# A change to a kernel

A Trainium2 kernel in raw Bass. Each change is traced through the code before it is run; then its result is given, and at the end why.

## The inputs

From the reference program:

~~~python
kernel_name = 'mk_early_fusion_d1_tok_img768_r4_c45caa'
~~~

The reference program's inputs, by name, type and shape:

~~~text
x: float32 [8, 3, 96, 96]
txt: float32 [8, 128, 192]
L0_tok_W_lin: float32 [192, 768]
L0_tok_b_lin: float32 [192]
L0_attn_w_qkv: float32 [576, 192]
L0_attn_b_qkv: float32 [576]
L0_attn_w_proj: float32 [192, 192]
L0_attn_b_proj: float32 [192]
L0_ffn_switch_w: float32 [192, 8]
L0_ffn_switch_b: float32 [8]
L0_ffn_w1: float32 [8, 192, 768]
L0_ffn_b1: float32 [8, 768]
L0_ffn_w2: float32 [8, 768, 192]
L0_ffn_b2: float32 [8, 192]
~~~

## The kernel

This version passes the check below. Parts that the changes do not touch are left out, as marked.

~~~python
import concourse.bass as bass
from concourse import mybir
from contextlib import ExitStack
B, CH, IMG, PATCH = 8, 3, 96, 16
D = 192
NIMG = (IMG // PATCH) ** 2
NTXT = 128
N = NIMG + NTXT
TOK = B * N
P = 128
T = -(-TOK // P)
LAST = TOK - (T - 1) * P
PD = CH * PATCH * PATCH
KC = PD // P
H, HD = 12, 16
HG, HQ = 3, 4
DC = D // 2
QKV = 3 * D
EXP, F = 8, 768
CAP = int(1.25 * TOK / EXP)
SLOTS = CAP + CAP % 2
SD = D + 2
NOBODY = 1e6
HALF = SLOTS // 2
FC = F // P
KR = N - P
EB = 3
ET = -(-B // EB)
EPS = 1.1920928955078125e-07
LNEPS = 1e-5
# ... lines 31 to 38 stand in the diff
    return P * t // N
def batches(t):
    return (P * t + rows(t) - 1) // N - first_batch(t) + 1
def pieces(b, lo, hi):
# ... lines 43 to 49 left out
C_ID, C_PAR, C_SEL, C_LOW, C_BSEL, C_EXP = 0, P, P + TOK, P + TOK + HG * N, 2 * P + TOK + HG * N, 2 * P + TOK + HG * N + 2 * T
C_TOK = C_EXP + T * EXP
C_END = C_TOK + T
def fusion_kernel(nc, x, wlin, blin, txt, wqkv, bqkv, bproj, sww, swb, w1, b1, w2, b2, consts, out):
    f32, bf16, i16, u16, u32 = (mybir.dt.float32, mybir.dt.bfloat16, mybir.dt.int16, mybir.dt.uint16,
# ... lines 55 to 57 left out
    AX = mybir.AxisListType
    ctx = ExitStack()
    with ctx:
        def sb(name, shape, dt=f32):
            return ctx.enter_context(nc.sbuf_tensor(name, shape, dt))[:]
# ... lines 63 to 67 left out
        slots = dram("slots", (EXP * SLOTS, SD), f32)
# ... lines 69 to 71 left out
        ident = cst[:, C_ID:C_ID + P]
# ... lines 73 to 77 left out
        ident_b = sb("ident_b", [P, P], bf16)
        sel_b = sb("sel_b", [P, HG * N], bf16)
        h = sb("h", [P, T, D])
        xT = sb("xT", [DC, 2, TOK])
        wprojT = sb("wprojT", [DC, 2, D], bf16)
        proj_scale = sb("proj_scale", [P, D])
        bproj_b = sb("bproj_b", [P, D])
        swb_b = sb("swb_b", [P, EXP])
# ... lines 86 to 92 stand in the diff
        std = sb("std", [P, T])
        rstd = sb("rstd", [P, T])
        ymax = sb("ymax", [P, T])
        ymin = sb("ymin", [P, T])
        rmax = sb("rmax", [P, T * H])
        gcol = sb("gcol", [P, 2])
        gred = sb("gred", [P, 2])
        sc = sb("sc", [P, 64])
        S = sb("S", [P, 2, H])
        lg = sb("lg", [P, 6, T, EXP])
        onehot = sb("onehot", [P, T, EXP], bf16)
        rt = sb("rt", [P, 8, T])
        slot = sb("slot", [P, T], u32)
        whose = sb("whose", [HALF, EXP, 2], u32)
        empty = sb("empty", [HALF, 16, SD])
        ones = sb("ones", [1, P])
        w1_a = sb("w1_a", [DC, HE, 2, F])
        w2_a = sb("w2_a", [P, HE, FC, D])
        def cutter(name, words):
            whole, at = sb(name, [P, words]), [0]
            def cut(n, dt=f32):
                if n is None:
                    at[0] = 0
                    return None
                assert at[0] + n <= words, (name, at, n)
                v = whole[:, at[0]:at[0] + n]
                at[0] += n
                return v if dt == f32 else v.bitcast(dt)
            return cut
        cut = cutter("attn", 3 * HG * TOK // 2 + 2 * B * D // 2 + T * P // 2)
# ... lines 123 to 129 left out
        G = cut(T * TOK // 2, bf16).rearrange("p (t n) -> p t n", n=TOK)
        cut(None)
        xeT = cut(2 * 2 * SLOTS).rearrange("p (k c n) -> p k c n", k=2, c=2)
        hT = cut(2 * FC * SLOTS).rearrange("p (k f n) -> p k f n", k=2, f=FC)
        oe = cut(2 * 2 * D).rearrange("p (k a d) -> p k a d", k=2, a=2)
        NB2 = EXP - HE
        cut = cutter("region", 18432)
        xn = cut(T * D).rearrange("p (t d) -> p t d", d=D)
        y = cut(T * QKV).rearrange("p (t c) -> p t c", c=QKV)
        yint = cut(T * QKV // 2, i16).rearrange("p (t c) -> p t c", c=QKV)
        emb_w = cut(KC * D).rearrange("p (c e) -> p c e", e=D)
        blin_b = cut(D)
        emb = cut(ET * D).rearrange("p (t e) -> p t e", e=D)
# ... lines 143 to 145 left out
        wqkvT = cut(2 * QKV).rearrange("p (c o) -> p c o", c=2)[0:DC]
        qk2 = y.rearrange("p t c -> p (t c)")[:, 0:T * 2 * D].bitcast(bf16).rearrange("p (t k c) -> p t k c", t=T, k=2 * HG)
        cut(None)
        bufs = {}
        for k in range(2):
            for n, words, dt in (("m", UW // 2, i16), ("q", UW // 2, i16), ("r", UW // 2, i16), ("pw", UW // 2, i16),
                                 ("x", UW // 2, u16), ("w", UW, f32), ("e", UW, f32)):
# ... lines 153 to 158 stand in the diff
        cut(None)
# ... lines 160 to 166 stand in the diff
        obuf_w = cut(T * D)
        obuf = obuf_w.rearrange("p (t d) -> p t d", d=D)
        cut(None)
        nm = cut(T * H)
# ... lines 171 to 173 left out
        parts = [cut(T * H // 2, bf16) for _ in range(3)]
        nb_parts = cut(T * P // 2, bf16).rearrange("p (t c) -> p t c", c=P)
        cut = cutter("xf", T * SD)
        xs = cut(T * SD).rearrange("p (t d) -> p t d", d=SD)
        xf = xs[:, :, 0:D]
        cut(None)
        oint = cut(T * D // 2, i16).rearrange("p (t d) -> p t d", d=D)
        obf = cut(T * D // 2, bf16).rearrange("p (t d) -> p t d", d=D)
        tie = probsT.rearrange("p u n -> p (u n)")[:, 0:TOK]
        wst = sb("wst", [DC, 8, 8])
        wproj_n = sb("wproj_n", [DC, 2, D], bf16)
        ps = ctx.enter_context(nc.psum_tensor("ps", [P, 8 * 512], f32))
        def bank(k, n=1):
            return ps[:, 512 * k:512 * (k + n)]
        def bankb(k, n=1):
            return ps[:, 512 * k:512 * (k + n)].bitcast(bf16)
        def w1_of(e):
# ... lines 191 to 198 stand in the diff
        s = {n: sem(n) for n in names}
        block = ctx.enter_context(nc.Block())
        text = [(b, pc) for b in range(B) for pc in pieces(b, NIMG, N)]
        image = [(b // EB, NIMG * (b % EB) + pc[2], pc) for b in range(B) for pc in pieces(b, 0, NIMG)]
# ... lines 203 to 205 left out
        def _(sp):
            def load(dst, src, what):
                sp.dma_start(dst, src).then_inc(s[what], 16)
            load(patches, x, "emb_in")
            load(emb_w, wlin, "emb_in")
            load(blin_b[0:1], blin.partition_broadcast(1), "emb_in")
            load(cst[:, :], consts, "cst_in")
            load(bqkv_b, bqkv.partition_broadcast(P), "bias_in")
            load(bproj_b[:, :], bproj.partition_broadcast(P), "bias_in")
            load(swb_b[:, :], swb.partition_broadcast(P), "bias_in")
            load(sww_s[:, :, :], sww, "bias_in")
# ... lines 217 to 232 stand in the diff
            sp.wait_ge(s["v_out"], 32)
            vb = v_dram.rearrange("(b n) c -> n b c", n=N)
            load(vmain.rearrange("p b u d -> p b (u d)"), vb[0:P], "v_in")
            sp.wait_ge(s["v_zero"], 2)
            for b in range(B):
                for g in range(HG):
                    load(vrest[KR * g:KR * (g + 1), b, :, HD * g:HD * (g + 1)],
                         vb[P:N, b, :].rearrange("n (j g d) -> n j g d", j=HQ, g=HG)[:, :, g, :], "v_in")
            sp.wait_ge(s["p_ok"], 2 * T)
            sp.wait_ge(s["inv_ok"], T)
# ... lines 243 to 254 stand in the diff
            pool.memset(ones, 1.0).then_inc(s["pool_zero"], 1)
            pool.memset(y[:, T - 1, :], 0.0).then_inc(s["pool_zero"], 1)
            pool.memset(lg, 0.0).then_inc(s["pool_zero"], 1)
            pool.memset(onehot, 0.0).then_inc(s["pool_zero"], 1)
            pool.memset(rmax, 0.0).then_inc(s["pool_zero"], 1)
            pool.memset(empty, 0.0).then_inc(s["pool_made"], 1)
            pool.wait_ge(s["pool_made"], 1)
            pool.memset(empty[:, :, D:D + 1], NOBODY).then_inc(s["pool_zero"], 1)
            pool.memset(vrest, 0.0).then_inc(s["v_zero"], 1)
# ... lines 264 to 274 stand in the diff
                pool.tensor_scalar(bufs["pw", k][:, 0:n], q, -128.0, 127.0 * 128.0, ALU.mult, ALU.add).then_inc(s["pw_ok"], 1)
            for t in range(T):
                R = rows(t)
                pool.wait_ge(s["y2_ok"], t + 1)
                pool.tensor_tensor(obuf[0:R, t, :], obuf[0:R, t, :], bproj_b[0:R, :], ALU.add).then_inc(s["y2_sum"], 1)
            pool.wait_ge(s["zeroed"], 16)
            pool.wait_ge(s["slot_ok"], 1)
            pool.wait_ge(s["xf_ok"], T + 2)
            for t in range(T):
                pool.indirect_dma_start(out=slots, out_offset=bass.IndirectOffsetOnAxis(ap=slot[0:rows(t), t:t + 1], axis=0),
                                        in_=xs[0:rows(t), t, :], in_offset=None, bounds_check=EXP * SLOTS - 1,
                                        oob_is_err=False).then_inc(s["scat"], 16)
            pool.wait_ge(s["stored"], 16 * T)
            pool.wait_ge(s["whose_ok"], 1)
            for e in range(EXP):
                pool.wait_ge(s["oe_ok"], 2 * (e + 1))
                for a in range(2):
                    pool.indirect_dma_start(out=out, out_offset=bass.IndirectOffsetOnAxis(ap=whose[0:HALF, e, a:a + 1], axis=0),
                                            in_=oe[0:HALF, e % 2, a, :], in_offset=None, bounds_check=TOK - 1, oob_is_err=False,
                                            compute_op=ALU.add).then_inc(s[("oe_out0", "oe_out1")[e % 2]], 16)
            pool.wait_ge(s["oe_out0"], 16 * EXP)
            pool.wait_ge(s["oe_out1"], 16 * EXP)
# ... lines 297 to 312 left out
        def _(pe):
            mm = nc.tensor.matmul
            tr = nc.tensor.transpose
            pe.wait_ge(s["emb_in"], 48)
            for j in range(ET):
                n = min(EB, B - EB * j) * NIMG
                if j == 0:
                    pe.wait_ge(s["pool_zero"], 2)
# ... lines 321 to 324 left out
                last.then_inc(s["emb_mm"], 1)
            pe.wait_ge(s["wdeq_ok"], 1)
            pe.wait_ge(s["cst_in"], 16)
# ... lines 328 to 331 left out
            last.then_inc(s["wT_mm"], 1)
            pe.wait_ge(s["wproj_ok"], 1)
# ... lines 334 to 341 left out
            last.then_inc(s["wT_mm"], 1)
            pe.wait_ge(s["wT_ok"], 3)
            def turn(t, src, ready, banks=(0, 1)):
# ... lines 345 to 348 left out
                last.then_inc(s["xnT_mm"], 1)
            def qkv(t):
                R = rows(t)
                pe.wait_ge(s["xT_ok"], t + 1)
                if t >= 3:
                    pe.wait_ge(s["y_ok"], t - 2)
# ... lines 355 to 358 left out
                last.then_inc(s["qkv_mm"], 1)
            for t in range(T + 1):
                if t < T:
                    if t >= 2:
                        pe.wait_ge(s["xT_ok"], t - 1)
# ... lines 364 to 366 left out
            def global_stat(n):
                pe.wait_ge(s["g_col"], n)
                for a in range(2):
                    last = tr(bank(7)[:, P * a:P * (a + 1)], gcol[:, a:a + 1].to_broadcast([P, P]), ident)
                last.then_inc(s["g_T"], 1)
# ... lines 372 to 378 stand in the diff
                    for g in range(HG):
                        last = tr(bankb(2 * k + t % 2)[:, P * g:P * g + R], qk2[0:R, t, HG * k + g, :], ident_b[0:R, 0:R])
                    last.then_inc(s[name], 1)
            for t in range(T):
                R = rows(t)
                pe.wait_ge(s["pair_ok"], 1 if t < TQ - 1 else 2)
# ... lines 385 to 398 left out
            def scores(t):
                if t >= 1:
                    pe.wait_ge(s["m_ok"], t)
# ... lines 402 to 424 left out
            def attend(t):
                b, nb_, R = first_batch(t), batches(t), rows(t)
                pe.wait_ge(s["pT_ok"], t + 1)
                if t == 0:
                    pe.wait_ge(s["v_in"], 16 * (1 + HG * B))
                if t >= 2:
                    pe.wait_ge(s["o_ok"], t - 1)
# ... lines 432 to 473 left out
            for t in range(T + 1):
                if t < T:
                    pe.wait_ge(s["xT_ok"], T + max(t - 3, 0))
                    turn(t, xf, ("xf_ok", t + 1), (0, 1, 3, 4))
                if t >= 1:
                    u, R = t - 1, rows(t - 1)
                    pe.wait_ge(s["xT_ok"], T + u + 1)
                    for c in range(2):
                        last = mm(bank(2)[0:R, EXP * u:EXP * (u + 1)], xT[:, c, P * u:P * u + R], sww_s[:, c, :],
                                  start=(c == 0), stop=(c == 1))
            last.then_inc(s["lg_mm"], 1)
            pe.wait_ge(s["p_col"], 1)
            for t in range(T):
                R = rows(t)
                last = tr(bank(3, 3)[:, P * t:P * t + R], rt[0:R, 2, t:t + 1].to_broadcast([R, P]), ident[0:R, 0:R])
            last.then_inc(s["prow_mm"], 1)
            for t in range(T):
# ... lines 491 to 508 stand in the diff
                    for a in range(2):
# ... lines 510 to 520 stand in the diff
                    for c in range(2):
                        last = mm(bank(2 + 3 * (e % 2) + f // 2)[:, SLOTS * (f % 2):SLOTS * (f % 2 + 1)],
                                  w1_of(e)[:, c, P * f:P * (f + 1)], xeT[0:DC, e % 2, c, :], start=(c == 0), stop=(c == 1))
                    if f % 2:
                        last.then_inc(s["h_mm"], 1)
# ... lines 526 to 543 stand in the diff
            A = nc.scalar.activation
            act.dma_start(wall, wqkv).then_inc(s["w_in"], 16)
            for j in range(ET):
# ... lines 547 to 556 stand in the diff
                  bank(3 + 2 * c, 2).rearrange("p (a o) -> p a o", a=2)[0:DC, :, 0:QKV // 2], ACT.Copy).then_inc(s["wT_ok"], 1)
# ... lines 558 to 572 stand in the diff
                lo = P * t
                for b in range(first_batch(t), first_batch(t) + batches(t)):
                    hi = min(N * (b + 1), P * t + rows(t))
                    last = A(kT[:, :, lo:hi],
                             bankb(2 + t % 2)[:, 0:HG * P].rearrange("p (g n) -> p g n", g=HG)[:, :, lo - P * t:hi - P * t],
# ... lines 578 to 583 stand in the diff
            def distance(t):
                act.wait_ge(s["s_mm"], t + 1)
                if t == 0:
                    act.wait_ge(s["v_out"], 32)
                if t >= 2:
                    act.wait_ge(s["r_ok"], t - 1)
                m = bufs["m", t % 2][:, 0:units(t) * N]
                if t < T - 1:
                    m = m.rearrange("p (a c) -> p a c", a=4)
                A(m, scores_view(t, 0), ACT.Relu, scale=sc[:, 20:21]).then_inc(s["m_ok"], 1)
            def square(t):
# ... lines 595 to 600 left out
                A(bufs["w", t % 2][:, 0:n], bufs["r", t % 2][:, 0:n], ACT.Square, bias=sc[:, 27:28]).then_inc(s["w_ok"], 1)
            def invert(t):
                act.wait_ge(s["e_ok"], t + 1)
                e = bufs["e", t % 2][:, 0:units(t) * N]
                A(e, e, ACT.Ln).then_inc(s["act_order"], 1)
                act.wait_ge(s["act_order"], t + 1)
                A(e, e, ACT.Exp, scale=-1.0).then_inc(s["inv_ok"], 1)
            def keep_probs(t):
# ... lines 609 to 613 left out
                A(probsT[0:HG * KR, H:H + k, :].rearrange("p u n -> p (u n)"),
                  bankb(4, 2)[0:HG * KR, P * H:P * (H + k)], ACT.Copy).then_inc(s["pT_ok"], 1)
            def first_of_out(t):
                R = rows(t)
                act.wait_ge(s["o_mm"], t + 1)
                A(obuf[0:R, t, :], bank(6 + t % 2)[0:R, 0:D], ACT.Copy, scale=batch_sel[0:R, t, 0:1]).then_inc(s["o_first"], 1)
# ... lines 620 to 631 left out
                    invert(i - 1)
            for t in range(T):
                R = rows(t)
# ... lines 635 to 650 stand in the diff
                        act.wait_ge(s["h_mm"], 3 * e + f // 2 + 1)
                        if e >= 2:
                            act.wait_ge(s["oe_mm"], e - 1)
                    last = A(hT[:, e % 2, f, :], bank(2 + 3 * (e % 2) + f // 2)[:, SLOTS * (f % 2):SLOTS * (f % 2 + 1)],
# ... lines 655 to 658 left out
        def _(dve):
            v = nc.vector
            made = {n: 0 for n in names}
            def done(ins, what="dve_order"):
                made[what] += 1
                ins.then_inc(s[what], 1)
                dve.wait_ge(s[what], made[what])
            dve.wait_ge(s["w_in"], 16)
# ... lines 667 to 676 left out
            for o in range(8):
                v.tensor_scalar(wdeq[:, o, :], wall[:, o, :], wst[:, o, 3:4], MAGIC, ALU.mult, ALU.add).then_inc(s["dve_order"], 1)
                made["dve_order"] += 1
            dve.wait_ge(s["dve_order"], made["dve_order"])
            for o in range(6):
                v.tensor_scalar(wdeq[:, o, :], wdeq[:, o, :], MAGIC, wst[:, o, 4:5], ALU.subtract, ALU.min).then_inc(s["dve_order"], 1)
# ... lines 683 to 685 left out
            last.then_inc(s["wproj_ok"], 1)
            dve.wait_ge(s["dve_order"], made["dve_order"])
            for o in range(6):
                last2 = v.tensor_scalar(wdeq[:, o, :], wdeq[:, o, :], wst[:, o, 2:3], None, ALU.mult)
            last2.then_inc(s["wdeq_ok"], 1)
# ... lines 691 to 718 stand in the diff
                                     bank(2 + 2 * (t % 3), 2).rearrange("p (a c) -> p a c", a=2)[0:R, :, 0:QKV // 2],
                                     bqkv_b[0:R].rearrange("p (a c) -> p a c", a=2), ALU.add), "y_ok")
# ... lines 721 to 728 stand in the diff
                dve.wait_ge(s["g_T"], made["g_T"])
                done(v.tensor_reduce(gred, bank(7)[:, 0:2 * P].rearrange("p (a n) -> p a n", a=2), AX.X, ALU.max))
                scale, ratio, top, inverse = (sc[:, at + k:at + k + 1] for k in range(4))
                done(v.tensor_scalar(gred, gred, 0.0, None, ALU.max))
                done(v.tensor_tensor(scale, gred[:, 0:1], gred[:, 1:2], ALU.add))
                done(v.tensor_scalar(scale, scale, 1.0 / 255.0 if kappa is None else kappa255, EPS, ALU.mult, ALU.max))
                if kappa is None:
                    done(v.reciprocal(ratio, scale))
                else:
                    done(v.reciprocal(inverse, scale))
                    done(v.tensor_scalar(ratio, inverse, kappa, None, ALU.mult))
                done(v.scalar_tensor_tensor(top, gred[:, 1:2], -1.0, ratio, ALU.mult, ALU.mult))
# ... lines 741 to 751 stand in the diff
                v.tensor_tensor(qT[:, :, P * t:P * t + R],
                                bankb(t % 2)[:, 0:HG * P].rearrange("p (g n) -> p g n", g=HG)[:, :, 0:R],
                                parity[:, P * t:P * t + R].unsqueeze(1).to_broadcast([P, HG, R]), ALU.mult).then_inc(s["q_ok"], 1)
                if t == TQ - 1 or t == T - 1:
                    b0, b1 = (0, PB) if t == TQ - 1 else (PB, B - 1)
                    dve.wait_ge(s["k_ok"], t + 1)
                    v.tensor_tensor(kpair[:, :, b0 * N:b1 * N], kT[:, :, b0 * N:b1 * N], kT[:, :, (b0 + 1) * N:(b1 + 1) * N],
                                    ALU.add).then_inc(s["pair_ok"], 1)
            sy = sc[:, 0:1]
# ... lines 761 to 763 left out
            for t in range(T):
# ... lines 765 to 769 left out
                v.tensor_reduce(ymin[:, t:t + 1], view, AX.XY if t < T - 1 else AX.X, ALU.min).then_inc(s["s0_read"], 1)
            dve.wait_ge(s["s0_read"], T)
            quantiser(4, rmax, ymin, sc[:, 8:9], sc[:, 9:10])
            dve.wait_ge(s["v_zero"], 2)
            done(v.tensor_scalar(nm, rmax, sc[:, 5:6], MAGIC, ALU.mult, ALU.add))
            v.tensor_scalar(sc[:, 20:21], sc[:, 5:6], -1.0, None, ALU.mult).then_inc(s["dve_order"], 1)
# ... lines 776 to 779 left out
            part = [nb_parts.rearrange("p t (j c) -> p t j c", j=HQ)[:, :, :, k:k + 7:3] for k in range(3)]
# ... lines 781 to 796 left out
            done(v.tensor_scalar(sc[:, 21:22], sc[:, 15:16], -1.0, None, ALU.mult))
            done(v.reciprocal(sc[:, 22:23], sc[:, 21:22]))
            done(v.tensor_scalar(sc[:, 23:24], sc[:, 22:23], 0.5, -0.5, ALU.mult, ALU.add))
            done(v.tensor_scalar(sc[:, 27:28], sc[:, 16:17], 0.5, None, ALU.mult), "half_b")
            done(v.tensor_scalar(sc[:, 28:29], sc[:, 27:28], sc[:, 27:28], -1.0, ALU.mult, ALU.mult))
            done(v.tensor_tensor(sc[:, 28:29], sc[:, 28:29], sc[:, 17:18], ALU.add))
            dve.wait_ge(s["nbT_mm"], 1)
# ... lines 804 to 810 stand in the diff
                                ALU.mult, ALU.add).then_inc(s["q_done"], 1)
            def times(t):
                k, n = t % 2, units(t) * N
# ... lines 814 to 816 left out
                v.tensor_scalar(bufs["r", k][:, 0:n], bufs["q", k][:, 0:n], sc[:, 21:22], None, ALU.mult).then_inc(s["qx_done"], 1)
            def rest(t):
# ... lines 819 to 821 left out
                v.tensor_tensor(r, r, bufs["m", k][:, 0:n], ALU.subtract).then_inc(s["r_ok"], 1)
# ... lines 823 to 835 left out
            def ratios(t):
                k, u = t % 2, units(t)
                dve.wait_ge(s["inv_ok"], t + 1)
                v.tensor_tensor(bufs["x", k][:, 0:u * N].rearrange("p (u n) -> p u n", n=N),
                                bufs["e", k][:, 0:u * N].rearrange("p (u n) -> p u n", n=N),
                                S[:, k, 0:u].unsqueeze(2).to_broadcast([P, u, N]), ALU.mult).then_inc(s["x_done"], 1)
# ... lines 842 to 845 left out
            def probs(t):
# ... lines 847 to 852 left out
                for dst, ks in ((p[:, 0:P * u], slice(0, P)), (p[:, P * u:N * u], slice(P, N))):
                    v.tensor_scalar(dst.rearrange("p (u n) -> p u n", u=u), xi[:, :, ks], 0x7F80, 0x7F80,
                                    ALU.bitwise_xor, ALU.bitwise_and).then_inc(s["p_ok"], 1)
            def second_of_out(t):
                R = rows(t)
                dve.wait_ge(s["o_first"], t + 1)
                if batches(t) == 2:
                    v.scalar_tensor_tensor(obuf[0:R, t, :], bank(6 + t % 2)[0:R, D:2 * D], batch_sel[0:R, t, 1:2],
# ... lines 861 to 866 stand in the diff
                if i < T:
                    quotient(i)
                if e is not None:
# ... lines 870 to 878 left out
                if e is not None:
                    exps(e, range(8, 12))
                if x is not None:
# ... lines 882 to 891 stand in the diff
            for t in range(T):
# ... lines 893 to 904 stand in the diff
            def wide(col):
                return rt[:, col, :].unsqueeze(2).to_broadcast([P, T, EXP])
            for t0, t1, R in ((0, T - 1, P), (T - 1, T, LAST)):
                done(v.tensor_tensor(L[0][0:R, t0:t1], bank(2)[0:R, EXP * t0:EXP * t1].rearrange("p (t e) -> p t e", e=EXP),
                                     swb_b[0:R, :].unsqueeze(1).to_broadcast([R, t1 - t0, EXP]), ALU.add))
            done(v.tensor_reduce(rt[:, 0, :], L[0], AX.X, ALU.max))
# ... lines 911 to 920 left out
            v.tensor_copy(xs[:, :, D + 1], rt[:, 2, :]).then_inc(s["xf_ok"], 1)
# ... lines 922 to 926 left out
            def below(t):
                R, hi = rows(t), P * t + rows(t)
                v.tensor_scalar(G[0:R, t, 0:hi], prow[0:R, 0:hi], rt[0:R, 2, t:t + 1], None, ALU.is_lt).then_inc(s["lt_ok"], 1)
            def ties(t):
# ... lines 931 to 933 left out
                v.tensor_tensor(G[0:R, t, lo:hi], G[0:R, t, lo:hi], tie[0:R, lo:hi], ALU.add).then_inc(s["cmp_ok"], 1)
            for t in range(T):
                below(t)
                if t < T - 1:
                    v.tensor_scalar(G[:, t, P * (t + 1):], prow[:, P * (t + 1):], rt[:, 2, t:t + 1], None,
                                    ALU.is_le).then_inc(s["le_ok"], 1)
# ... lines 940 to 946 stand in the diff
            done(v.tensor_reduce(rt[:, 4, :], L[5], AX.X, ALU.add))
            done(v.tensor_scalar(rt[:, 5, :], rt[:, 4, :], float(CAP), 1e6, ALU.is_ge, ALU.mult))
            done(v.tensor_scalar(rt[:, 6, :], rt[:, 3, :], float(EXP), float(SLOTS), ALU.add, ALU.mult))
            done(v.tensor_tensor(rt[:, 5, :], rt[:, 5, :], rt[:, 4, :], ALU.add))
            done(v.tensor_tensor(slot[:, :], rt[:, 5, :], rt[:, 6, :], ALU.add), "slot_ok")
            done(v.tensor_scalar(rt[:, 7, :], rt[:, 4, :], float(CAP), None, ALU.is_ge))
            done(v.tensor_tensor(rt[:, 7, :], rt[:, 7, :], rt[:, 2, :], ALU.mult))
            for t in range(T):
# ... lines 955 to 979 stand in the diff
    p = np.arange(P)
    c[p, C_ID + p] = 1.0
    tok = np.arange(TOK)
    c[:, C_PAR:C_PAR + TOK] = ((p[:, None] // HD) % 2 == (tok[None, :] // N) % 2)
    for j in range(HQ):
# ... lines 985 to 1029 left out
~~~

## The check

Each version is built for the chip and then run in the instruction-level simulator with its race detector on. The run must end, and the outputs must be finite and agree with the reference within bounds. A version can fail by a data race, a semaphore race, a deadlock, NaN or inf, wrong values, a read of memory that it has not written, or a refusal by the build. The simulator fills memory that was never written with NaN and refuses most reads of bytes that still belong to an earlier tile.

## Change 1, to the kernel above

~~~diff
--- before.py
+++ after.py
@@ -31,8 +31,13 @@
 MAGIC = 1.5 * 2.0 ** 23
 PSCALE = 2.0 ** 111
 RSCALE = (4.0 / 3.0) * (1.0 - 2.0 ** -9 * (1.0 - 2.0 ** -9)) * 2.0 ** 112
+LNT = ((0, EB * N // P), (EB * N // P, 2 * EB * N // P), (2 * EB * N // P, T))
+assert ET == 3
 TQ = T // 2 + 1
 PB = P * TQ // N - 1
+YT = (0, 2, 4, 6, 8)
+Y2T = tuple(t + 1 for t in YT[1:])
+DC0 = 3
 def rows(t):
     return P if t < T - 1 else LAST
 def first_batch(t):
@@ -86,7 +91,6 @@
         sww_s = sb("sww_s", [DC, 2, EXP])
         probsT = sb("probsT", [P, 16, P], bf16)
         b1_s = sb("b1_s", [P, EXP, FC])
-        b2_s = sb("b2_s", [EXP, D])
         stat = sb("stat", [P, T, 6])
         mv = sb("mv", [P, T, 2])
         var = sb("var", [P, T])
@@ -153,6 +157,7 @@
                 bufs[n, k] = cut(words, dt)
         cut(None)
         w1_b = cut(NB2 * 2 * F).rearrange("p (e c f) -> p e c f", e=NB2, c=2)
+        b2_s = cut(EXP * D).rearrange("p (e d) -> p e d", e=EXP)
         w2_b = cut(NB2 * FC * D).rearrange("p (e c d) -> p e c d", e=NB2, c=FC)
         cut = cutter("share", EXP * 2 * SD)
         patches = cut(KC * B * NIMG).rearrange("p (c n) -> p c n", c=KC)
@@ -160,7 +165,6 @@
         oT = cut(TOK, bf16).rearrange("p (c n) -> p c n", c=2)[0:DC]
         cut(None)
         prow = cut(TOK)
-        cnt = cut(TOK)[0:EXP]
         cut(None)
         xe = cut(EXP * 2 * SD).rearrange("p (e a d) -> p e a d", e=EXP, a=2)
         cut = cutter("obuf", T * D)
@@ -191,8 +195,8 @@
             return w1_a[:, e] if e < HE else w1_b[0:DC, e - HE]
         def w2_of(e):
             return w2_a[:, e] if e < HE else w2_b[:, e - HE]
-        names = ("cst_in emb_in w_in bias_in txt_in h_in ffn_in ffn_in2 zeroed v_out v_in v_zero xe_in oe_out0 oe_out1 scat gath stored "
-                 "pool_zero emb_mm emb_sb var_ok std_ok xn_ok xnT_mm xT_ok wdeq_ok wproj_ok wT_mm wT_ok qkv_mm y_ok g_col g_T qkv_int "
+        names = ("yint_ok v_int h_in0 h_in1 h_in2 xe_first oe_read cst_in emb_in w_in bias_in txt_in h_in ffn_in ffn_in2 zeroed v_out v_in v_zero xe_in oe_out0 oe_out1 scat gath stored "
+                 "pool_zero emb_mm emb_sb var_ok std_ok xn_ok xnT_mm xT_ok wdeq_ok wproj_ok wT_mm wT_ok qkv_mm y_ok g_col g_T copy_a copy_b "
                  "qT_mm kT_mm q_ok k_ok pair_ok s0_mm s0_read nb_ok nbT_mm nbT_ok s_mm m_ok r_ok w_ok e_ok inv_ok p_ok "
                  "pT_mm pT_ok o_mm o_ok obf_ok oT_mm oT_ok pr_mm y2_ok xf_ok lg_mm lg_ok ex_ok p_col prow_mm prow_ok "
                  "cmp_ok cnt_mm cnt_ok cntT_mm slot_ok xeT_mm xeT_ok h_mm h_ok oe_mm oe_ok out_ok dve_order act_order cst_b pool_made clamp_ok q_done pw_ok y2_sum o_first nb_free clamp_at half_b qx_done x_done pow_done tie_ok lt_ok le_ok whose_ok").split()
@@ -217,16 +221,15 @@
             sp.wait_ge(s["pool_zero"], 1)
             for b, (t, r, n, k) in text:
                 load(h[r:r + k, t, :], txt[b, n - NIMG:n - NIMG + k, :], "txt_in")
-            for j, n, (t, r, m, k) in image[0::2]:
+            for j, n, (t, r, m, k) in image:
                 sp.wait_ge(s["emb_sb"], j + 1)
-                load(h[r:r + k, t, :], emb[n:n + k, j, :], "h_in")
+                load(h[r:r + k, t, :], emb[n:n + k, j, :], ("h_in0", "h_in1", "h_in2")[j])
             sp.wait_ge(s["pool_zero"], 7)
             load(slots.rearrange("(p a) d -> p a d", p=HALF), empty, "zeroed")
             load(w1_a[:, :, :, :], w1[:, 0:HE], "ffn_in")
             load(w2_a[:, :, :, :], w2[:, 0:HE], "ffn_in")
             load(b1_s[:, :, :], b1, "ffn_in")
-            load(b2_s[:, :], b2, "ffn_in")
-            sp.wait_ge(s["qkv_int"], 5)
+            sp.wait_ge(s["v_int"], 1)
             vint = yint.bitcast(bf16)
             load(v_dram[0:(T - 1) * P, :].rearrange("(t p) c -> p t c", p=P), vint[:, 0:T - 1, 2 * D:], "v_out")
             load(v_dram[(T - 1) * P:, :], vint[0:LAST, T - 1, 2 * D:], "v_out")
@@ -243,12 +246,14 @@
             sp.wait_ge(s["pT_mm"], T)
             load(w1_b[0:DC], w1[:, HE:], "ffn_in2")
             load(w2_b, w2[:, HE:], "ffn_in2")
+            load(b2_s, b2.partition_broadcast(P), "ffn_in2")
             for t in range(T):
                 sp.wait_ge(s["out_ok"], t + 1)
                 load(out[P * t:P * t + rows(t), :], h[0:rows(t), t, :], "stored")
             sp.wait_ge(s["scat"], 16 * T)
             for e in range(EXP):
-                load(xe[0:HALF, e], slots[e * SLOTS:(e + 1) * SLOTS, :].rearrange("(a p) d -> p a d", a=2), "xe_in")
+                load(xe[0:HALF, e], slots[e * SLOTS:(e + 1) * SLOTS, :].rearrange("(a p) d -> p a d", a=2),
+                     "xe_first" if e == 0 else "xe_in")
         @block.gpsimd
         def _(pool):
             pool.memset(h[:, T - 1, :], 0.0).then_inc(s["pool_zero"], 1)
@@ -264,11 +269,12 @@
             pool.memset(obuf_w, 0.0).then_inc(s["v_zero"], 1)
             for t in range(T):
                 k, n = t % 2, units(t) * N
-                pool.wait_ge(s["m_ok"], t + 1)
-                if t == 0:
+                m, q = bufs["m", k][:, 0:n], bufs["q", k][:, 0:n]
+                if t == DC0:
                     pool.wait_ge(s["clamp_at"], 1)
-                m, q = bufs["m", k][:, 0:n], bufs["q", k][:, 0:n]
-                pool.tensor_scalar(m, m, sc[:, 24:25], None, ALU.min).then_inc(s["clamp_ok"], 1)
+                if t >= DC0:
+                    pool.wait_ge(s["m_ok"], t + 1)
+                    pool.tensor_scalar(m, m, sc[:, 24:25], None, ALU.min).then_inc(s["clamp_ok"], 1)
                 pool.wait_ge(s["q_done"], t + 1)
                 if t >= 2:
                     pool.wait_ge(s["e_ok"], t - 1)
@@ -372,7 +378,8 @@
             global_stat(1)
             for t in range(T):
                 R = rows(t)
-                pe.wait_ge(s["qkv_int"], 2 if t < TQ else 4)
+                pe.wait_ge(s["copy_a"], 1 if t < TQ else 2)
+                pe.wait_ge(s["copy_b"], 1 if t < TQ else 2)
                 for k, name, ok in ((0, "qT_mm", "q_ok"), (1, "kT_mm", "k_ok")):
                     if t >= 2:
                         pe.wait_ge(s[ok], t - 1)
@@ -491,18 +498,13 @@
                 R = rows(t)
                 pe.wait_ge(s["cmp_ok"], t + 1)
                 pe.wait_ge(s["le_ok"], min(t + 1, T - 1))
-                for c in range(3):
-                    w = min(512, TOK - 512 * c)
-                    last = mm(bank(c)[0:EXP, 0:w], onehot[0:R, t, :], G[0:R, t, 512 * c:512 * c + w],
-                              start=(t == 0), stop=(t == T - 1))
+                for i in range(T):
+                    last = mm(bank(6)[0:rows(i), EXP * i:EXP * (i + 1)], G[0:R, t, P * i:P * i + rows(i)], onehot[0:R, t, :],
+                              start=(t == 0), stop=True, skip_group_check=(t > 0))
             last.then_inc(s["cnt_mm"], 1)
-            pe.wait_ge(s["cnt_ok"], 1)
-            for t in range(T):
-                R = rows(t)
-                last = tr(bank(6)[0:R, EXP * t:EXP * (t + 1)], cnt[:, P * t:P * t + R], ident[0:EXP, 0:EXP])
-            last.then_inc(s["cntT_mm"], 1)
-            def expert_in(e):
-                pe.wait_ge(s["xe_in"], 16 * EXP)
+            def expert_turn(e):
+                if e <= 1:
+                    pe.wait_ge(s["xe_first" if e == 0 else "xe_in"], 16 if e == 0 else 16 * (EXP - 1))
                 if e >= 1:
                     pe.wait_ge(s["xeT_ok"], e)
                 for c in range(2):
@@ -510,11 +512,12 @@
                         last = tr(bank(0)[0:DC, SLOTS * c + HALF * a:SLOTS * c + HALF * (a + 1)],
                                   xe[0:HALF, e, a, DC * c:DC * (c + 1)], ident[0:HALF, 0:HALF])
                 last.then_inc(s["xeT_mm"], 1)
+            def expert_in(e):
                 pe.wait_ge(s["xeT_ok"], e + 1)
                 if e == 0:
-                    pe.wait_ge(s["ffn_in"], 64)
+                    pe.wait_ge(s["ffn_in"], 48)
                 if e == HE:
-                    pe.wait_ge(s["ffn_in2"], 32)
+                    pe.wait_ge(s["ffn_in2"], 48)
                 for f in range(FC):
                     if e >= 2 and f % 2 == 0:
                         pe.wait_ge(s["h_ok"], 3 * (e - 2) + f // 2 + 1)
@@ -526,18 +529,21 @@
             def expert_out(e):
                 pe.wait_ge(s["h_ok"], 3 * (e + 1))
                 if e >= 1:
-                    pe.wait_ge(s["oe_ok"], 2 * e)
+                    pe.wait_ge(s["oe_read"], e)
                 for a in range(2):
                     o = bank(1)[0:HALF, D * a:D * (a + 1)]
-                    mm(o, ident[0:EXP, e:e + 1].to_broadcast([EXP, HALF]), b2_s[:, :], start=True, stop=False)
                     for f in range(FC):
                         last = mm(o, hT[:, e % 2, f, HALF * a:HALF * (a + 1)], w2_of(e)[:, f, :],
-                                  start=False, stop=(f == FC - 1))
+                                  start=(f == 0), stop=(f == FC - 1))
                 last.then_inc(s["oe_mm"], 1)
+            expert_turn(0)
             expert_in(0)
+            expert_turn(1)
             for e in range(EXP):
                 if e + 1 < EXP:
                     expert_in(e + 1)
+                if e + 2 < EXP:
+                    expert_turn(e + 2)
                 expert_out(e)
         @block.scalar
         def _(act):
@@ -547,10 +553,11 @@
                 n = min(EB, B - EB * j) * NIMG
                 act.wait_ge(s["emb_mm"], j + 1)
                 A(emb[0:n, j, :], bank(j)[0:n, 0:D], ACT.Copy).then_inc(s["emb_sb"], 1)
-                for jj, m, (t, r, _, k) in image[1::2]:
-                    if jj == j:
-                        act.wait_ge(s["emb_sb"], j + 1)
-                        act.dma_start(h[r:r + k, t, :], emb[m:m + k, j, :]).then_inc(s["h_in"], 16)
+            def deviation(c, n):
+                t0, t1 = LNT[c]
+                act.wait_ge(s["var_ok"], n + 1)
+                A(std[:, t0:t1], var[:, t0:t1], ACT.Sqrt).then_inc(s["std_ok"], 1)
+            deviation(0, 0)
             act.wait_ge(s["wT_mm"], 1)
             for c in range(2):
                 A(wqkvT[:, c, :].rearrange("p (a o) -> p a o", a=2),
@@ -558,15 +565,20 @@
             act.wait_ge(s["wT_mm"], 2)
             A(wprojT[:, :, :].rearrange("p c o -> p (c o)"), bankb(7)[0:DC, 0:2 * D], ACT.Copy).then_inc(s["wT_ok"], 1)
             A(proj_scale[:, :], bank(7)[:, 256:256 + D], ACT.Copy).then_inc(s["wT_ok"], 1)
-            act.wait_ge(s["var_ok"], 1)
-            A(std[:, :], var[:, :], ACT.Sqrt).then_inc(s["std_ok"], 1)
+            deviation(1, 1)
             def keep_turned(t, n, banks=(0, 1)):
                 R = rows(t)
                 act.wait_ge(s["xnT_mm"], n + 1)
                 A(xT[:, :, P * t:P * t + R], bank(banks[t % len(banks)])[0:DC, 0:2 * P].rearrange("p (c n) -> p c n", c=2)[:, :, 0:R],
                   ACT.Copy).then_inc(s["xT_ok"], 1)
             for t in range(T):
+                if t == 1:
+                    deviation(2, 2)
                 keep_turned(t, t)
+            for n, (t0, t1) in enumerate(((0, TQ), (TQ, T))):
+                act.wait_ge(s["yint_ok"], n + 1)
+                A(qk2.rearrange("p t k (j a d) -> p t (k j) a d", j=HQ, a=2)[:, t0:t1, :, 1, :],
+                  yint[:, t0:t1, 0:2 * D].rearrange("p t (x d) -> p t x d", d=HD), ACT.Copy).then_inc(s["copy_b"], 1)
             act.wait_ge(s["cst_in"], 16)
             for t in range(T):
                 act.wait_ge(s["kT_mm"], t + 1)
@@ -578,6 +590,7 @@
                              ACT.Copy, scale=parity[:, N * b:N * b + 1])
                     lo = hi
                 last.then_inc(s["k_ok"], 1)
+            A(yint.bitcast(bf16)[:, :, 2 * D:], yint[:, :, 2 * D:], ACT.Copy).then_inc(s["v_int"], 1)
             act.wait_ge(s["nbT_mm"], 1)
             A(nbT, bankb(4, 2)[:, 0:T * P], ACT.Copy).then_inc(s["nbT_ok"], 1)
             act.preload_act_table_set("natural_log_exp_and_others")
@@ -635,16 +648,17 @@
                 act.wait_ge(s["oT_mm"], t + 1)
                 A(oT[:, :, P * t:P * t + R], bankb(t % 2)[0:DC, 0:2 * P].rearrange("p (c n) -> p c n", c=2)[:, :, 0:R],
                   ACT.Copy).then_inc(s["oT_ok"], 1)
-            act.wait_ge(s["var_ok"], 2)
-            A(std[:, :], var[:, :], ACT.Sqrt).then_inc(s["std_ok"], 1)
-            for t in range(T):
+            deviation(0, 3)
+            for t in range(T):
+                if t == 1:
+                    deviation(1, 4)
+                if t == LNT[1][0] + 1:
+                    deviation(2, 5)
                 keep_turned(t, T + t, (0, 1, 3, 4))
             act.wait_ge(s["lg_ok"], 1)
             A(lg[:, 3, :, :], lg[:, 2, :, :], ACT.Exp).then_inc(s["ex_ok"], 1)
             act.wait_ge(s["prow_mm"], 1)
             A(prow, bank(3, 3)[:, 0:TOK], ACT.Copy).then_inc(s["prow_ok"], 1)
-            act.wait_ge(s["cnt_mm"], 1)
-            A(cnt, bank(0, 3)[0:EXP, 0:TOK], ACT.Copy).then_inc(s["cnt_ok"], 1)
             for e in range(EXP):
                 for f in range(FC):
                     if f % 2 == 0:
@@ -691,28 +705,23 @@
             dve.wait_ge(s["cst_in"], 16)
             v.tensor_copy(ident_b[:, :], ident).then_inc(s["cst_b"], 1)
             v.tensor_copy(sel_b[:, :], cst[:, C_SEL:C_SEL + HG * N]).then_inc(s["cst_b"], 1)
-            def layer_norm(dst, ok):
-                for t in range(T):
+            def layer_norm(dst, ok, t0, t1):
+                for t in range(t0, t1):
                     v.bn_stats(stat[:, t, :], h[:, t, :]).then_inc(s["dve_order"], 1)
-                    made["dve_order"] += 1
+                made["dve_order"] += t1 - t0
                 dve.wait_ge(s["dve_order"], made["dve_order"])
-                for t in range(T):
+                for t in range(t0, t1):
                     v.bn_aggr(mv[:, t, :], stat[:, t, :]).then_inc(s["dve_order"], 1)
-                    made["dve_order"] += 1
+                made["dve_order"] += t1 - t0
                 dve.wait_ge(s["dve_order"], made["dve_order"])
-                v.tensor_scalar(var[:, :], mv[:, :, 1], LNEPS, None, ALU.add).then_inc(s["var_ok"], 1)
+                v.tensor_scalar(var[:, t0:t1], mv[:, t0:t1, 1], LNEPS, None, ALU.add).then_inc(s["var_ok"], 1)
                 made["std_ok"] += 1
                 dve.wait_ge(s["std_ok"], made["std_ok"])
-                done(v.reciprocal(rstd[:, :], std[:, :]))
-                for t in range(T):
+                done(v.reciprocal(rstd[:, t0:t1], std[:, t0:t1]))
+                for t in range(t0, t1):
                     v.tensor_scalar(dst[:, t, :], h[:, t, :], mv[:, t, 0:1], rstd[:, t:t + 1],
                                     ALU.subtract, ALU.mult).then_inc(s[ok], 1)
-            dve.wait_ge(s["txt_in"], 16 * len(text))
-            dve.wait_ge(s["h_in"], 16 * len(image))
-            layer_norm(xn, "xn_ok")
-            dve.wait_ge(s["bias_in"], 64)
-            dve.wait_ge(s["pool_zero"], 6)
-            for t in range(T):
+            def qkv_out(t):
                 R = rows(t)
                 dve.wait_ge(s["qkv_mm"], t + 1)
                 done(v.tensor_tensor(y[0:R, t, :].rearrange("p (a c) -> p a c", a=2),
@@ -721,8 +730,21 @@
                 v.tensor_reduce(ymax[:, t:t + 1], y[:, t, :], AX.X, ALU.max).then_inc(s["dve_order"], 1)
                 v.tensor_reduce(ymin[:, t:t + 1], y[:, t, :], AX.X, ALU.min).then_inc(s["dve_order"], 1)
                 made["dve_order"] += 2
+            dve.wait_ge(s["txt_in"], 16 * len(text))
+            dve.wait_ge(s["pool_zero"], 6)
+            dve.wait_ge(s["bias_in"], 64)
+            dve.wait_ge(s["h_in0"], 16 * sum(im[0] == 0 for im in image))
+            layer_norm(xn, "xn_ok", *LNT[0])
+            dve.wait_ge(s["h_in1"], 16 * sum(im[0] == 1 for im in image))
+            layer_norm(xn, "xn_ok", *LNT[1])
+            qkv_out(0)
+            dve.wait_ge(s["h_in2"], 16 * sum(im[0] == 2 for im in image))
+            layer_norm(xn, "xn_ok", *LNT[2])
+            for t in range(1, T):
+                qkv_out(t)
             dve.wait_ge(s["dve_order"], made["dve_order"])
             def quantiser(at, mx, mn, kappa=None, kappa255=None):
+                dve.wait_ge(s["dve_order"], made["dve_order"])
                 done(v.tensor_reduce(gcol[:, 0:1], mx, AX.X, ALU.max))
                 done(v.tensor_reduce(gcol[:, 1:2], mn, AX.X, ALU.min, negate=True), "g_col")
                 made["g_T"] += 1
@@ -741,11 +763,9 @@
                 done(v.tensor_scalar(top, top, MAGIC, 255.0 - MAGIC, ALU.add, ALU.add))
             quantiser(0, ymax, ymin)
             for t0, t1 in ((0, TQ), (TQ, T)):
-                done(v.tensor_scalar(yint[:, t0:t1, :], y[:, t0:t1, :], sc[:, 1:2], sc[:, 2:3], ALU.mult, ALU.min))
-                for a in range(2):
-                    v.tensor_copy(qk2.rearrange("p t k (j a d) -> p t (k j) a d", j=HQ, a=2)[:, t0:t1, :, a, :],
-                                  yint[:, t0:t1, 0:2 * D].rearrange("p t (x d) -> p t x d", d=HD)).then_inc(s["qkv_int"], 1)
-            v.tensor_copy(yint.bitcast(bf16)[:, :, 2 * D:], yint[:, :, 2 * D:]).then_inc(s["qkv_int"], 1)
+                done(v.tensor_scalar(yint[:, t0:t1, :], y[:, t0:t1, :], sc[:, 1:2], sc[:, 2:3], ALU.mult, ALU.min), "yint_ok")
+                v.tensor_copy(qk2.rearrange("p t k (j a d) -> p t (k j) a d", j=HQ, a=2)[:, t0:t1, :, 0, :],
+                              yint[:, t0:t1, 0:2 * D].rearrange("p t (x d) -> p t x d", d=HD)).then_inc(s["copy_a"], 1)
             for t in range(T):
                 R = rows(t)
                 dve.wait_ge(s["qT_mm"], t + 1)
@@ -804,7 +824,12 @@
             done(v.memset(obuf[:, T - 1, :], 0.0), "nb_free")
             def quotient(t):
                 k, n = t % 2, units(t) * N
-                dve.wait_ge(s["clamp_ok"], t + 1)
+                if t < DC0:
+                    m = bufs["m", k][:, 0:n]
+                    dve.wait_ge(s["m_ok"], t + 1)
+                    done(v.tensor_scalar(m, m, sc[:, 24:25], None, ALU.min))
+                else:
+                    dve.wait_ge(s["clamp_ok"], t + 1 - DC0)
                 if t >= 4:
                     dve.wait_ge(s["pT_mm"], t - 3)
                 v.tensor_scalar(bufs["q", k][:, 0:n], bufs["m", k][:, 0:n], sc[:, 22:23], sc[:, 23:24],
@@ -861,6 +886,11 @@
                                            obuf[0:R, t, :], ALU.mult, ALU.add).then_inc(s["o_ok"], 1)
                 else:
                     v.engine_nop().then_inc(s["o_ok"], 1)
+            def range_of(part, col, ok, n):
+                dve.wait_ge(s[ok], n)
+                v.tensor_reduce(ymax[:, col:col + 1], part, AX.XY, ALU.max).then_inc(s["dve_order"], 1)
+                v.tensor_reduce(ymin[:, col:col + 1], part, AX.XY, ALU.min).then_inc(s["dve_order"], 1)
+                made["dve_order"] += 2
             for i in range(T + 5):
                 e = i - 1 if 1 <= i <= T else None
                 x = i - 2 if 2 <= i <= T + 1 else None
@@ -882,10 +912,13 @@
                     powers(x)
                 if i >= 5:
                     second_of_out(i - 5)
+                if i == T + 2:
+                    range_of(obuf[:, 0:T - 2, :], 0, "o_ok", T - 2)
+                if i == T + 4:
+                    range_of(obuf[:, T - 2:, :], 1, "o_ok", T)
                 if x is not None:
                     probs(x)
-            dve.wait_ge(s["o_ok"], T)
-            quantiser(36, obuf_w, obuf_w, sy, sc[:, 10:11])
+            quantiser(36, ymax[:, 0:2], ymin[:, 0:2], sy, sc[:, 10:11])
             done(v.tensor_scalar(oint, obuf, sc[:, 37:38], sc[:, 38:39], ALU.mult, ALU.min))
             done(v.tensor_copy(obf, oint), "obf_ok")
             done(v.tensor_scalar(proj_scale[:, :], proj_scale[:, :], sc[:, 36:37], None, ALU.mult))
@@ -893,12 +926,16 @@
                 R = rows(t)
                 dve.wait_ge(s["pr_mm"], t + 1)
                 v.tensor_tensor(obuf[0:R, t, :], bank(2 + t % 4)[0:R, 0:D], proj_scale[0:R, :], ALU.mult).then_inc(s["y2_ok"], 1)
-            dve.wait_ge(s["y2_sum"], T)
-            quantiser(44, obuf_w, obuf_w)
+                if t in Y2T:
+                    n = Y2T.index(t)
+                    range_of(obuf[:, YT[n]:YT[n + 1], :], n, "y2_sum", YT[n + 1])
+            range_of(obuf[:, YT[-1]:, :], len(Y2T), "y2_sum", T)
+            quantiser(44, ymax[:, 0:len(YT)], ymin[:, 0:len(YT)])
             dve.wait_ge(s["oT_mm"], T)
             done(v.tensor_scalar(oint, obuf, sc[:, 45:46], sc[:, 46:47], ALU.mult, ALU.min))
-            done(v.scalar_tensor_tensor(h[:, :, :], oint, sc[:, 44:45], h[:, :, :], ALU.mult, ALU.add))
-            layer_norm(xf, "xf_ok")
+            for t0, t1 in LNT:
+                done(v.scalar_tensor_tensor(h[:, t0:t1, :], oint[:, t0:t1, :], sc[:, 44:45], h[:, t0:t1, :], ALU.mult, ALU.add))
+                layer_norm(xf, "xf_ok", t0, t1)
             v.tensor_copy(xs[:, :, D], token_no).then_inc(s["xf_ok"], 1)
             dve.wait_ge(s["lg_mm"], 1)
             L = [lg[:, k, :, :] for k in range(6)]
@@ -940,7 +977,7 @@
                 if t >= 1:
                     ties(t - 1)
             ties(T - 1)
-            dve.wait_ge(s["cntT_mm"], 1)
+            dve.wait_ge(s["cnt_mm"], 1)
             for t0, t1, R in ((0, T - 1, P), (T - 1, T, LAST)):
                 done(v.tensor_tensor(L[5][0:R, t0:t1], bank(6)[0:R, EXP * t0:EXP * t1].rearrange("p (t e) -> p t e", e=EXP),
                                      onehot[0:R, t0:t1, :], ALU.mult))
@@ -955,25 +992,28 @@
                 R = rows(t)
                 v.scalar_tensor_tensor(h[0:R, t, :], xf[0:R, t, :], rt[0:R, 7, t:t + 1], h[0:R, t, :],
                                        ALU.mult, ALU.add).then_inc(s["out_ok"], 1)
-            for e in range(EXP + 1):
-                if e < EXP:
-                    if e == 0:
-                        dve.wait_ge(s["xe_in"], 16 * EXP)
-                        v.tensor_copy(whose, xe[0:HALF, :, :, D]).then_inc(s["whose_ok"], 1)
-                    dve.wait_ge(s["xeT_mm"], e + 1)
-                    if e >= 2:
-                        dve.wait_ge(s["h_mm"], 3 * (e - 1))
-                    v.tensor_copy(xeT[0:DC, e % 2], bank(0)[0:DC, 0:2 * SLOTS].rearrange("p (c n) -> p c n", c=2)
-                                  ).then_inc(s["xeT_ok"], 1)
-                if e >= 1:
-                    u = e - 1
-                    dve.wait_ge(s["oe_mm"], u + 1)
-                    if u >= 2:
-                        dve.wait_ge(s[("oe_out0", "oe_out1")[u % 2]], 32 * (u // 2))
-                    for a in range(2):
-                        last = v.tensor_scalar(oe[0:HALF, u % 2, a, :], bank(1)[0:HALF, D * a:D * (a + 1)],
-                                               xe[0:HALF, u, a, D + 1:D + 2], None, ALU.mult)
-                        last.then_inc(s["oe_ok"], 1)
+            def keep_expert(e):
+                dve.wait_ge(s["xeT_mm"], e + 1)
+                if e >= 2:
+                    dve.wait_ge(s["h_mm"], 3 * (e - 1))
+                v.tensor_copy(xeT[0:DC, e % 2], bank(0)[0:DC, 0:2 * SLOTS].rearrange("p (c n) -> p c n", c=2)
+                              ).then_inc(s["xeT_ok"], 1)
+            keep_expert(0)
+            dve.wait_ge(s["xe_in"], 16 * (EXP - 1))
+            v.tensor_copy(whose, xe[0:HALF, :, :, D]).then_inc(s["whose_ok"], 1)
+            keep_expert(1)
+            dve.wait_ge(s["ffn_in2"], 48)
+            for e in range(EXP):
+                if e + 2 < EXP:
+                    keep_expert(e + 2)
+                dve.wait_ge(s["oe_mm"], e + 1)
+                if e >= 2:
+                    dve.wait_ge(s[("oe_out0", "oe_out1")[e % 2]], 32 * (e // 2))
+                o = oe[0:HALF, e % 2]
+                done(v.tensor_tensor(o, bank(1)[0:HALF, 0:2 * D].rearrange("p (a d) -> p a d", a=2),
+                                     b2_s[0:HALF, e, :].unsqueeze(1).to_broadcast([HALF, 2, D]), ALU.add), "oe_read")
+                for a in range(2):
+                    v.tensor_scalar(o[:, a, :], o[:, a, :], xe[0:HALF, e, a, D + 1:D + 2], None, ALU.mult).then_inc(s["oe_ok"], 1)
 def constants():
     import numpy as np
     c = np.zeros((P, C_END), np.float32)
~~~

### Trace

1. Hunk list, in diff order.
 - Constants: LNT, YT, Y2T, DC0.
 - b2_s moves from its own tensor to the "region" cutter, between w1_b and w2_b. cnt is dropped.
 - Names: yint_ok, v_int, h_in0..2, xe_first, oe_read, copy_a and copy_b are added; qkv_int is replaced.
 - SP: all image loads go on h_inj, there is a wait on v_int, b2 goes on ffn_in2, and expert 0 goes on xe_first.
 - Pool: the clamp runs only from t = 3.
 - PE: waits on copy_a/copy_b, counts straight into bank 6, expert_turn split out, bias matmul removed.
 - ACT: deviation(c, n) slices, copy_b, v_int, cnt copy removed.
 - DVE: layer_norm(dst, ok, t0, t1), qkv_out, copy_a, clamp for t < 3, range_of, a chunked residual plus layer_norm(xf), and a bias add in the expert loop.

2. Numbers. N = 36 + 128 = 164, TOK = 1312, T = 11, LAST = 32, SD = 194, D = 192. EB*N//P = 492//128 = 3 and 984//128 = 7, so LNT = (0,3), (3,7), (7,11). TQ = 6. YT = (0,2,4,6,8), Y2T = (3,5,7,9).

3. First layer norm: could ACT and DVE lock? ACT's deviation(0,0) waits var_ok 1, which DVE gives after h_in0. wdeq_ok and wproj_ok come before it on DVE, so PE's wT work is free to run. deviation(1,1) waits var_ok 2, given before qkv_out(0). DVE's qkv_out(0) waits qkv_mm 1. PE runs turn(0), turn(1), qkv(0), and that needs only xT_ok 1 from keep_turned(0,0), which ACT runs before `if t == 1: deviation(2, 2)`. DVE then does LN chunk 2 and gives var_ok 3. There is no cycle. Tiles 0..2 end at token 383 and j = 0 images cover tokens up to 491; tiles 3..6 end at 895 against 983. The data are present, because text is waited for in full.

4. copy_a, copy_b: does qk2, an alias of y, overwrite words that still have to be read? qk2 tile t takes y words 384t..384t+383. Chunk 0 writes words 0..2303. The second yint op reads y from word 6*576 = 3456. They are disjoint. Chunk 1 writes 2304..4223 after yint_ok 2 on ACT, and after `done(..., "yint_ok")` on DVE. v_int touches only yint columns from 2D on, in place, so it is clear of copy_a's reads. PE waits on both copy semaphores.

5. Clamp: for t < 3 DVE waits m_ok and clamps with done(). At t = 3 DVE waits clamp_ok 1, which is Pool's first increment, after m_ok 4. Pool reaches it after pw(2), which needs q_done 3 and e_ok 1. Iterations 1 and 2 on DVE provide those. Closed.

6. Range reductions: at i = 13 the first call reads obuf tiles 0..8 after o_ok 9, while ACT may be writing tiles 9 and 10 only. At i = 15 tiles 9 and 10 follow o_ok 11. In projection, t = 3 reduces tiles 0..1 with y2_sum 2. quantiser now begins with a wait on dve_order, so ymax and ymin have landed.

7. Chunked residual on DVE:
 `for t0, t1 in LNT: done(v.scalar_tensor_tensor(h[:, t0:t1, :], oint[:, t0:t1, :], ...)); layer_norm(xf, "xf_ok", t0, t1)`.
 Do oint and xf share bytes? The cutter "xf" has T*SD = 2134 words. xs is cut first and `xf = xs[:, :, 0:D]`. Then `cut(None)` sets the offset back to 0 and oint is cut at words 0..1055 (11*96), with obf at 1056..2111. They share the storage.

8. First trip: the residual reads oint tiles 0..2, words 0..287. layer_norm(xf, 0, 3) then writes xf tiles 0..2 at words 0..191, 194..385 and 388..579. oint tile t sits at words 96t..96t+95, so tiles 3, 4 and 5 (288..575) and the head of tile 6 (576..579) are partly or wholly replaced by fp32 normalised values. The second trip reads oint[:, 3:7], words 288..671, which holds those bytes. Before the change a single residual op read all of oint before any xf write.

9. Middle and last: layer_norm(xf, 3, 7) writes words 582..1355 apart from the pad columns. The third trip reads oint tiles 7..10 at words 672..1055, nearly all of them overwritten. h of tiles 3..10 is built from halves of floats read as int16. It is finite, but the residual is wrong.

10. Is the overlap also unordered? The last xf writes carry `.then_inc(s[ok], 1)` with ok = "xf_ok". layer_norm ends there, and DVE has no wait on xf_ok. The next DVE instruction is the residual of the following chunk, reading words 288..671, where xf tiles 1 and 2 were just written. The Trainium skill's VectorE page says that the DRAIN does not make a same-engine read after write safe and that a semaphore is needed. The done() after the residual comes too late. No other wait lies between, so write and read race on each of the two later trips.

11. Counts: `mm(bank(6)[..., EXP*i...], ..., start=(t == 0), stop=True, skip_group_check=(t > 0))`. At t = 0 all eleven i use start in one bank. The Trainium skill's PSUM page says that a first_mm clears the bits of the whole 2 KiB bank over the written quadrants. After i = 10 (32 rows), columns 0..71 have clear bits everywhere, and tile 9's are clear in quadrant 0. At t = 1, i = 0 finds clear bits and overwrites, so tile 0's counts vanish. Ranks then come out too low and slots collide. This is a second source of wrong values, later in the run.

12. Experts: PE's expert_turn(e+2) waits xeT_ok e+2, given by keep_expert(e+1). keep_expert(e+2) on DVE waits xeT_mm e+3 and h_mm 3(e+1). PE issues both before expert_out(e), so there is no cycle. Bank 1 is guarded by oe_read. b2_s is waited for through ffn_in2 48, and its load follows p_ok, inv_ok and pT_mm, so bufs are finished. HE's line is left out, so the region sum cannot be formed.

13. Weighing: step 10 is met first, certain on every schedule, since nothing orders the xf writes with the oint reads. Even if the accesses ran in order, step 8 would give finite wrong values. The race detector should report the race on the "xf" storage before outputs are compared; wrong values is the second choice.

Verdict before the run: it fails with a data race (chance of passing: 3 in 100).

### Result

The version failed with a data race.

~~~text
RaceCondition: Single-core race (core 0)
READ(xf) without proper synchronization with prior op WRITE(xf) which is DVE instruction #463, but this READ is only synchronized with DVE instructions through #461.
Prior Instruction I-3102 : DVE TensorScalarPtr out=[dt.float32@xf_set+194:[[2134, 128], [1, 192]]] in=[dt.float32@h_set+192:[[2112, 128], [1, 192]], dt.float32@mv_set+2:[[22, 128], [1, 1]], dt.float32@rstd_set+1:[[11, 128], [1, 1]]] op0=AluOpType.subtract reverse0=False op1=AluOpType.mult reverse1=False apply_transpose=False is_tensor_scalar_addr=False is_scalar_tensor_tensor=False is_tensor_tensor_scan=False negate_second_output=False  update:S[xf_ok]++1
Current Instruction I-3104 : DVE TensorScalarPtr out=[dt.float32@h_set+576:[[2112, 128], [1, 768]]] in=[dt.int16@xf_set+576:[[4268, 128], [1, 768]], dt.float32@sc_set+44:[[64, 128], [1, 1]], dt.float32@h_set+576:[[2112, 128], [1, 768]]] op0=AluOpType.mult reverse0=False op1=AluOpType.add reverse1=False apply_transpose=False is_tensor_scalar_addr=False is_scalar_tensor_tensor=True is_tensor_tensor_scan=False negate_second_output=False  update:S[dve_order]++1
~~~

## Trying a fix

Steps 8 to 10 found this. The #463 write is xf tile 1 at word 194; the READ at int16 offset 576 is oint[:, 3:7], ordered only through #461. All oint reads must precede xf writes. Step 11's interleaved bank 6 groups are mended too.

~~~diff
--- before.py
+++ after.py
@@ -495,11 +495,11 @@
                 last = tr(bank(3, 3)[:, P * t:P * t + R], rt[0:R, 2, t:t + 1].to_broadcast([R, P]), ident[0:R, 0:R])
             last.then_inc(s["prow_mm"], 1)
-            for t in range(T):
-                R = rows(t)
-                pe.wait_ge(s["cmp_ok"], t + 1)
-                pe.wait_ge(s["le_ok"], min(t + 1, T - 1))
-                for i in range(T):
+            pe.wait_ge(s["cmp_ok"], T)
+            pe.wait_ge(s["le_ok"], T - 1)
+            for i in range(T):
+                for t in range(T):
+                    R = rows(t)
                     last = mm(bank(6)[0:rows(i), EXP * i:EXP * (i + 1)], G[0:R, t, P * i:P * i + rows(i)], onehot[0:R, t, :],
-                              start=(t == 0), stop=True, skip_group_check=(t > 0))
+                              start=(t == 0), stop=(t == T - 1))
             last.then_inc(s["cnt_mm"], 1)
             def expert_turn(e):
@@ -934,6 +934,6 @@
             dve.wait_ge(s["oT_mm"], T)
             done(v.tensor_scalar(oint, obuf, sc[:, 45:46], sc[:, 46:47], ALU.mult, ALU.min))
+            done(v.scalar_tensor_tensor(h[:, :, :], oint, sc[:, 44:45], h[:, :, :], ALU.mult, ALU.add))
             for t0, t1 in LNT:
-                done(v.scalar_tensor_tensor(h[:, t0:t1, :], oint[:, t0:t1, :], sc[:, 44:45], h[:, t0:t1, :], ALU.mult, ALU.add))
                 layer_norm(xf, "xf_ok", t0, t1)
             v.tensor_copy(xs[:, :, D], token_no).then_inc(s["xf_ok"], 1)
~~~

One residual followed by done() consumes all of oint before any xf write, while layer_norm stays in three slices. Each bank 6 group now runs to its end before the next start clears bits, so finished sums survive and the group check stays on. The DVE comparisons wait for no count, so the later PE waits close no cycle. No space total changes. A race in the rewritten expert loop, hidden by the early stop, remains the main risk. Chance of passing: 85 in 100.

The patched version passed the check.

The run confirms both hunks together under the check; it was not run on a chip, and the bank 6 hunk was not tested alone. The patch cures the reads of overwritten integers; `oint` and `xf` still share their storage. It gives up the residual's split over `LNT`, and the counts' overlap with the comparisons, since PE first waits for `cmp_ok` T. "All oint reads must precede xf writes" is too strong: separate storage for the integers would also do.

## Why change 1 failed

The deciding rule is the message's: a read needs a synchronised order after the write it overlaps. The Trainium skill's VectorE page agrees that the DRAIN does not make a same-engine read after write safe and that a semaphore removes the stale read. Before the change one residual consumed all of `oint` ahead of `layer_norm`. A wait alone would leave the integers overwritten. A chip is harmed too: even in strict program order the second residual reads normalised floats as int16.

Bank 6 follows another rule, from the Trainium skill's PSUM page: a starting matmul clears the written-bits of its whole bank over the quadrants it writes, so an unfinished group there overwrites its partial sum at its next matmul. Running each group to its end first keeps the finished data, as the clear spares data. The old counting, one row of `cnt` per expert in banks 0 to 2, had one open group to a bank.

The trace in hindsight. The forecast before the run was right. Steps 7, 8 and 10 decided it. Step 9 is false in "h of tiles 3..10 is built from halves of floats": `oint` tile 6 is words 576..671 and only 576..579 are overwritten by then, so 8 of its 192 values are bad. The runs do not settle step 11: the failing version stopped at the race, and the patched version changed both places at once. By the Trainium skill's PSUM page it is a real fault. Step 12 left the region sum open because HE's line is left out; the version was built and ran as far as the race, so the cutter's `assert at[0] + n <= words` held.

To carry over. When one whole-tensor operation is split into chunks interleaved with later writes, check in words whether those writes alias the source that later chunks still read. If they do, the reads of the shared bytes must be ordered before the writes, or the two must have separate storage; a wait that only orders the reads after the writes removes the race and leaves wrong values.
